# A change to a kernel

A Trainium2 kernel in raw Bass. Each change is traced through the code before it is run; then its result is given, and at the end why.

## The inputs

From the reference program:

~~~python
kernel_name = 'mk_gnn_resnorm_d1_gnn_r8_98109c'
_drawn_inputs = setup_inputs
def setup_inputs(seed: int=0):
    np.random.seed(seed)
    _w = jnp.asarray
    def _rec_inputs():
        import jax
        import jax.numpy as jnp
        _gk = jax.random.key(seed)
        x = -8.776e-05 + 1 * jax.random.normal(jax.random.fold_in(_gk, 1), (12500, 128), jnp.float32)
        src = jax.random.randint(jax.random.fold_in(_gk, 2), (400000,), 0, 12500, jnp.int32)
        dst = jnp.minimum((12500 * jax.random.uniform(jax.random.fold_in(_gk, 3), (400000,)) ** 2.0).astype(jnp.int32), 99999)
        _o = jnp.argsort(dst, stable=True)
        src = src[_o]
        dst = dst[_o]
        edge_weight = jax.random.uniform(jax.random.fold_in(_gk, 12), (400000,), jnp.float32, 0.0, 12)
        return (x, src, dst, edge_weight)
    x, src, dst, edge_weight = _rec_inputs()
    def _L0_gnn_setup():
        import jax, jax.numpy as jnp
        import numpy as np
        import math
        N_ATOMS = 5000
        HIDDEN = 128
        NUM_RBF = 50
        CUTOFF = 10.0
        N_EDGES = 80000
        key = jax.random.key(seed)
        ks = jax.random.split(key, 12)
        s = lambda fan_in: 1.0 / np.sqrt(fan_in)
        inp = {'h': jax.random.normal(ks[0], (N_ATOMS, HIDDEN), dtype=jnp.float32), 'edge_index': jax.random.randint(ks[1], (2, N_EDGES), 0, N_ATOMS, dtype=jnp.int64), 'distances': jax.random.uniform(ks[2], (N_EDGES,), dtype=jnp.float32) * 12.0, 'fw1': jax.random.uniform(ks[3], (NUM_RBF, HIDDEN), jnp.float32, -s(NUM_RBF), s(NUM_RBF)), 'fb1': jnp.zeros((HIDDEN,), jnp.float32), 'fw2': jax.random.uniform(ks[4], (HIDDEN, HIDDEN), jnp.float32, -s(HIDDEN), s(HIDDEN)), 'fb2': jnp.zeros((HIDDEN,), jnp.float32), 'pw': jax.random.uniform(ks[5], (HIDDEN, HIDDEN), jnp.float32, -s(HIDDEN), s(HIDDEN)), 'pb': jnp.zeros((HIDDEN,), jnp.float32), 'mw1': jax.random.uniform(ks[6], (HIDDEN, HIDDEN), jnp.float32, -s(HIDDEN), s(HIDDEN)), 'mb1': jnp.zeros((HIDDEN,), jnp.float32), 'mw2': jax.random.uniform(ks[7], (HIDDEN, HIDDEN), jnp.float32, -s(HIDDEN), s(HIDDEN)), 'mb2': jnp.zeros((HIDDEN,), jnp.float32)}
        return inp
    _L0_gnn_all = _L0_gnn_setup()
    _L0_gnn_in = {k: v for k, v in _L0_gnn_all.items() if k in ('fw1', 'fb1', 'fw2', 'fb2', 'pw', 'pb', 'mw1', 'mb1', 'mw2', 'mb2')}
    del _L0_gnn_all
    return {'x': x, 'src': src, 'dst': dst, 'edge_weight': edge_weight, 'L0_gnn_fw1': _L0_gnn_in['fw1'], 'L0_gnn_fb1': _L0_gnn_in['fb1'], 'L0_gnn_fw2': _L0_gnn_in['fw2'], 'L0_gnn_fb2': _L0_gnn_in['fb2'], 'L0_gnn_pw': _L0_gnn_in['pw'], 'L0_gnn_pb': _L0_gnn_in['pb'], 'L0_gnn_mw1': _L0_gnn_in['mw1'], 'L0_gnn_mb1': _L0_gnn_in['mb1'], 'L0_gnn_mw2': _L0_gnn_in['mw2'], 'L0_gnn_mb2': _L0_gnn_in['mb2']}
def setup_inputs(seed=0):
    import zlib
    import numpy as np
    out = dict(_drawn_inputs(seed))
    spreads = {'L0_gnn_fb1': (0.0, 0.8),
     'L0_gnn_fb2': (0.0, 0.346),
     'L0_gnn_pb': (0.0, 0.432),
     'L0_gnn_mb1': (0.0, 0.512),
     'L0_gnn_mb2': (0.0, 0.1)}
    factors = {'edge_weight': 4.688, 'L0_gnn_fw1': 8.0, 'L0_gnn_fw2': 7.36, 'L0_gnn_pw': 3.245}
    for name, (base, spread) in spreads.items():
        noise = np.random.default_rng([zlib.crc32(name.encode()), seed]).standard_normal(out[name].shape)
        drawn = base * np.exp(spread * noise) if base else spread * noise
        out[name] = jnp.asarray(drawn.astype(out[name].dtype))
    for name, factor in factors.items():
        out[name] = (out[name] * factor).astype(out[name].dtype)
    return out
~~~

## The kernel

This version passes the check below. Parts that the changes do not touch are left out, as marked.

~~~python
import math
from contextlib import ExitStack
import concourse.bass as bass
from concourse import mybir
F32, I32, I16, BF16 = mybir.dt.float32, mybir.dt.int32, mybir.dt.int16, mybir.dt.bfloat16
ALU, ACT, AX = mybir.AluOpType, mybir.ActivationFunctionType, mybir.AxisListType
NODES, HIDDEN, EDGES = 12500, 128, 400000
RBF, CUTOFF, EPS = 50, 10.0, 1e-5
WIDTH = CUTOFF / RBF * 0.5
P = 128
ROW_COLS = (509, 660, 660, 660, 636)
ROW_FIRST = [P * sum(ROW_COLS[:g]) for g in range(len(ROW_COLS))]
# ... lines 13 to 23 left out
MACRO = 4
UNIT = 4 * MACRO
WINDOW = 64
AGG_COLS = 12800
WIDE = 512
ALL_WINDOWS = AGG_COLS // WIDE
TILES = 564
MACROS = TILES // MACRO
GROUP_STARTS = (0, 88, 200, 316, 436, TILES)
GROUPS = len(GROUP_STARTS) - 1
GROUP_SIZES = [GROUP_STARTS[k + 1] - GROUP_STARTS[k] for k in range(GROUPS)]
UNITS = -(-TILES // UNIT)
TABLE_TILES = TILES + 2
TABLE_SLOTS = TABLE_TILES * P
FIRST_EMPTIED = P
REST_EMPTIED = TABLE_TILES - FIRST_EMPTIED
SLOT_MACROS = 4
GATHERED_TILES = max(SLOT_MACROS * MACRO, 2 * UNIT)
def group_of(m):
    k = max(g for g in range(GROUPS) if GROUP_STARTS[g] <= MACRO * m)
    return k, MACRO * m - GROUP_STARTS[k]
SHARED = ((160, 4), (304, 2), (TILES, 1))
def sharing(m):
    return next(tiles for end, tiles in SHARED if MACRO * m < end)
ADDED_BY = [0]
for _m in range(MACROS):
    ADDED_BY.append(ADDED_BY[-1] + MACRO // sharing(_m))
ALL_TILES = EDGES // P
GENERAL_TILES = 125
ALL_GROUPS = ALL_TILES // GENERAL_TILES
ALL_UNITS = P // UNIT
CHUNK = 4
SLICE_NODES = P * CHUNK
SLICES = -(-NODES // SLICE_NODES)
CHUNK_ROWS = 125
CHUNK_NODES = CHUNK_ROWS * CHUNK
CHUNKS = NODES // CHUNK_NODES
# ... lines 61 to 67 stand in the diff
FB2, MB2 = range(2)
N_BIAS = 2
CLEARED = 5
ROOT_MAGIC = 1595932665.0
ROOT_STEPS = ((0.703952253 * 2.38924456, -0.703952253), (1.5, -0.5))
COS = [(-1) ** k / math.factorial(2 * k) for k in range(9)]
N_DROP, N_SHIFT0, N_PAIR = 0, 3, 3 + max(STEPS)
N_COUNT, N_ADDRESS, N_CHECK, N_LOAD = 3, 5, 7, 15
N_SELECT, N_ANGLE, N_COSINE, N_ROWS, N_TABLES = 17, 18, 19, 20, 22
def start_of(k):
    return GROUP_STARTS[k - 1] // MACRO - 3
def slice_rows(i):
    return min(SLICE_NODES, NODES - i * SLICE_NODES) // CHUNK
def is_last(i):
    return i % CHUNKS == LAST
def in_parts(rows):
    return [(0, rows)] if rows % 16 == 0 else [(0, rows // 16 * 16), (rows // 16 * 16, rows)]
def out_parts(i):
    return in_parts(CHUNK_ROWS) if i % CHUNKS >= LAST - 2 else [(0, CHUNK_ROWS)]
def slice_transfers(i):
    return sum(len(in_parts(slice_rows(j))) for j in range(i % RING, i + 1, RING))
def out_transfers(i):
# ... lines 90 to 96 stand in the diff
    with ctx:
        def sb(name, shape, dtype=F32):
            return ctx.enter_context(nc.sbuf_tensor(name, shape, dtype))
        def sem(name):
            return ctx.enter_context(nc.semaphore(name))
        proj = nc.dram_tensor("proj_rows", (TABLE_ROWS, HIDDEN), F32).ap()
        slot_tables = nc.dram_tensor("slot_tables", (THIRDS * TABLE_SLOTS, 2), I32).ap()
        tile_dist = nc.dram_tensor("tile_dist", (UNITS * UNIT, P), F32).ap()
        edge_tiles = [a.rearrange("(t s) -> t s", s=P) for a in (edge_weight, src, dst)]
        def edge_rows(a, g):
            return a[ROW_FIRST[g]:ROW_FIRST[g] + P * ROW_COLS[g]].rearrange("(r c) -> r c", c=ROW_COLS[g])
        def table_part(c, tile, slots):
            at = c * TABLE_SLOTS + tile * P
            return slot_tables[at:at + P * slots, :].rearrange("(p s) c -> p (s c)", s=slots)
        def rows_of(table, first, rows):
            return table[first:first + CHUNK * rows, :].rearrange("(p j) f -> p (j f)", j=CHUNK)
        def slice_of(table, i):
            return rows_of(table, i * SLICE_NODES, slice_rows(i))
        def chunk_of(table, i):
            return rows_of(table, i % CHUNKS * CHUNK_NODES, CHUNK_ROWS)
        def ring_of(i, lo, hi):
            return x_ring[lo:hi, i % RING, :]
        ident = sb("ident", [P, P])
        ident_halves = ident.bitcast(BF16)
        all_ones = sb("all_ones", [P, P])
        earlier = sb("earlier", [P, P])
        iota_i = sb("iota_i", [P, WIDE], I32)
        iota_f = sb("iota_f", [P, WIDE])
# ... lines 125 to 166 left out
        before = sb("before", [P, ROW_GROUPS + 1])
        address_i = sb("address_i", [P, 1], I32)
        near_count = sb("near_count", [P, 1])
        worse = sb("worse", [P, 1])
        bad = sb("bad", [P, 1])
        pieces = [sb(f"piece{i}", [P, P, 2], I32) for i in range(THIRDS)]
        pieces_f = [piece.bitcast(F32) for piece in pieces]
        row_ids = sb("row_ids", [P, P], I32)
        row_dist = sb("row_dist", [P, P])
        row_cut = sb("row_cut", [P, P])
        row_src = sb("row_src", [P, P])
        row_dst = sb("row_dst", [P, P])
        row_int = sb("row_int", [P, 3, P], I32)
        row_a = sb("row_a", [P, P])
        row_b = sb("row_b", [P, P])
        row_min = sb("row_min", [P, 1])
        row_mins = sb("row_mins", [P, P])
        from_lead = {n: sb(f"from_lead{n}", [P, P]) for n in (4, 2)}
        reach_t = sb("reach_t", [P, P])
        reach = sb("reach", [P, 1])
        src_tab = [sb(f"src_tab{i}", [P, P], I32) for i in range(2)]
        dst_tab = [sb(f"dst_tab{i}", [P, P]) for i in range(2)]
        cut_tab = [sb(f"cut_tab{i}", [P, P]) for i in range(2)]
        base_tab = [sb(f"base_tab{i}", [1, P], I32) for i in range(2)]
        outside_i = sb("outside_i", [P, 1], I32)
        dist_bc = sb("dist_bc", [P, 2, MACRO, 2 * P])
        square = sb("square", [P, MACRO * 2 * P])
# ... lines 194 to 201 stand in the diff
        x_t = sb("x_t", [P, 2, 512])
        node_act = sb("node_act", [P, CHUNK_NODES])
        stats = sb("stats", [P, CHUNK, 6])
        mean_var = sb("mean_var", [P, RING, CHUNK, 2])
        var_eps = sb("var_eps", [P, RING, CHUNK])
        var_i = var_eps.bitcast(I32)
        root = sb("root", [P, RING, CHUNK])
        root_i = root.bitcast(I32)
        root_sq = sb("root_sq", [P, RING, CHUNK])
        rstd = sb("rstd", [P, RING, CHUNK])
        shift = sb("shift", [P, RING, CHUNK])
        def bank(name):
            return ctx.enter_context(nc.psum_tensor(name, [P, 512], F32))
        ps_h = [bank("ps_h0"), bank("ps_h1")]
        ps_w = [bank("ps_w0"), bank("ps_w1")]
        ps_sum = [bank("ps_sum0"), bank("ps_sum1")]
        ps_rows = bank("ps_rows")
        ps_node = bank("ps_node")
        def node_bank(i):
            return ps_rows if is_last(i) else ps_node
        weights_loaded = sem("weights_loaded")
        biases_loaded = sem("biases_loaded")
        pb_loaded = sem("pb_loaded")
        biases_split = sem("biases_split")
        bias_placed = sem("bias_placed")
# ... lines 227 to 256 left out
        class Pass:
            def __init__(self, name, slots):
# ... lines 259 to 266 left out
                self.rbf_ready = sem(name + "_rbf_ready")
# ... lines 268 to 271 left out
                self.msg_ready = sem(name + "_msg_ready")
                self.summed = sem(name + "_summed")
                self.added = sem(name + "_added")
        main = Pass("main", SLOT_MACROS)
# ... lines 276 to 303 left out
        def _(sp):
# ... lines 305 to 324 left out
            def load_x(i):
                for lo, hi in in_parts(slice_rows(i)):
                    sp.dma_start(ring_of(i, lo, hi), slice_of(x, i)[lo:hi, :]).then_inc(x_loaded[i % RING], 16)
            def load_unit(unit, parity, loaded, macros=MACRO):
                rows = tile_dist[bass.ds(unit * UNIT, MACRO * macros), :]
# ... lines 330 to 343 left out
            for i in range(SLICES):
                sp.wait_ge(proj_copied, i + 1)
                for lo, hi in in_parts(slice_rows(i)):
                    sp.dma_start(slice_of(proj, i)[lo:hi, :], ring_of(i, lo, hi)).then_inc(proj_stored[i % RING], 16)
# ... lines 348 to 364 left out
            def store_out(i):
# ... lines 366 to 369 left out
                for lo, hi in out_parts(i):
                    sp.dma_start(chunk_of(out, i)[lo:hi, :], ring_of(i, lo, hi)).then_inc(out_stored[i % RING], 16)
# ... lines 372 to 375 left out
            def nodes(m):
                for i in range(CHUNKS):
                    at, place = rooted(i)
                    if i < LAST - 2 and m == at + 4 + place:
# ... lines 380 to 383 left out
            for unit in range(UNITS):
                for m in range(MACRO * unit - 10, MACRO * unit - 6):
                    prepare(m + 1)
                    nodes(m)
                k = group_of(min(MACRO * unit + MACRO, MACROS) - 1)[0]
                sp.wait_ge(dist_stored, 16 * (k + 1))
                if unit >= 2:
                    sp.wait_ge(main.squared, unit)
                load_unit(unit, unit % 2, main.dist_loaded, min(MACRO, MACROS - MACRO * unit))
                if unit == 2:
                    empty_rest()
                if unit == 3:
                    for i in range(RING):
                        load_x_again(i)
            for m in range(MACRO * UNITS - 10, MACROS + 4):
                nodes(m)
            for i in range(LAST - 2, CHUNKS):
# ... lines 401 to 428 left out
        def _(pool):
# ... lines 430 to 440 left out
            step(nc.gpsimd.iota(iota_i[:, :], pattern=[[1, WIDE]], base=0, channel_multiplier=0))
            step(nc.gpsimd.tensor_copy(iota_f[:, :], iota_i[:, :]))
# ... lines 443 to 462 left out
            for i, after in enumerate(NODE_AFTER):
                last = nc.gpsimd.memset(chunk_tile[:, i:i + 1], float(P * MACRO * after))
# ... lines 465 to 497 left out
            for m in range(MACROS):
# ... lines 499 to 502 left out
                if m >= SLOT_MACROS:
                    pool.wait_ge(main.msg_ready, m - SLOT_MACROS + 1)
# ... lines 505 to 520 left out
        def _(act):
# ... lines 522 to 530 left out
            def put_bias(i):
                rows = slice_rows(i)
                nc.scalar.activation(ps_w[i % 2][0:rows, :].rearrange("p (j f) -> p j f", j=CHUNK),
                                     pb_bc[0:rows, :, :].to_broadcast([rows, CHUNK, P]), ACT.Copy)
            def zeros(n):
                return ones_cols[:, 0:WIDE].rearrange("p (a n) -> p a n", a=1).to_broadcast([P, n // WIDE, WIDE])
            act.wait_ge(const_built, 1)
            nc.scalar.activation(dist_bc[:, :, :, :].rearrange("p u m (a n) -> p (u m a) n", n=2 * P)
                                 .rearrange("p (b a) n -> p b (a n)", a=2), zeros(2 * MACRO * 2 * P), ACT.Copy,
                                 scale=0.0).then_inc(dist_cleared, 1)
            act.wait_ge(pb_loaded, 16)
            act.wait_ge(banks_marked, 1)
            for i in range(2):
                put_bias(i)
            take_turned(0)
            for i in range(SLICES):
                if i + 1 < SLICES:
                    take_turned(i + 1)
                act.wait_ge(projected, i + 1)
                rows = slice_rows(i)
                nc.scalar.activation(x_ring[0:rows, i % RING, :], ps_w[i % 2][0:rows, :], ACT.Copy)\
                  .then_inc(proj_copied, 1)
                if i + 2 < SLICES:
                    act.wait_ge(proj_copied, i + 1)
                    put_bias(i + 2)
            act.wait_ge(const_built, 4)
            act.wait_ge(biases_split, 1)
            for part in range(3):
                nc.scalar.dma_start(bias_lanes[part:part + 1, :, :], bias_parts[0:1, part, :, :])\
                  .then_inc(bias_placed, 16)
            for i in range(CLEARED):
                n = AGG_COLS // CLEARED
                nc.scalar.activation(agg[:, n * i:n * (i + 1)].rearrange("p (a n) -> p a n", n=WIDE),
                                     zeros(n), ACT.Copy, scale=0.0)\
                  .then_inc(sums_cleared, 1)
            def radial(p, unit, parity, loads, macros=MACRO):
                n = 2 * P * macros
                act.wait_ge(p.dist_loaded[parity], loads)
                nc.scalar.activation(square[:, 0:n], dist_bc[:, parity, 0:macros, :].rearrange("p m s -> p (m s)"),
                                     ACT.Square, bias=rbf_shift[:, 0:1], scale=rbf_scale[:, 0:1]).then_inc(p.squared, 1)
                act.wait_ge(p.squared, unit + 2)
                nc.scalar.activation(rbf[:, parity, 0:macros, :].rearrange("p m s -> p (m s)"), square[:, 0:n], ACT.Exp,
                                     scale=-1.0 / (2.0 * WIDTH * WIDTH)).then_inc(p.rbf_ready, 1)
            def silu(p, macro, parity):
                act.wait_ge(p.h_ready, macro + 1)
                nc.scalar.activation(act_t[:, parity, :], ps_h[parity][:, :], ACT.Silu).then_inc(p.act_ready, 1)
            def node_silu(i):
                act.wait_ge(node_h, i + 1)
                if i >= 1:
                    act.wait_ge(node_out, i)
                nc.scalar.activation(node_act[:, :].rearrange("f (j p) -> f j p", j=CHUNK),
                                     node_bank(i)[:, 0:CHUNK_NODES].rearrange("f (p j) -> f j p", j=CHUNK),
                                     ACT.Silu, bias=mb1_col[:, 0:1]).then_inc(node_act_ready, 1)
            def normalise(i):
                act.wait_ge(node_scaled, BATCH_OF[i] + 1 if i < CHUNKS else len(ROOTS) + i - CHUNKS + 1)
                for t in range(CHUNK):
                    row = ring_of(i, 0, CHUNK_ROWS)[:, t * P:(t + 1) * P]
                    last = nc.scalar.activation(row, row, ACT.Identity, scale=rstd[0:CHUNK_ROWS, i % RING, t:t + 1],
                                                bias=shift[0:CHUNK_ROWS, i % RING, t:t + 1])
                last.then_inc(node_normed, 1)
            def nodes(m):
                for i, after in enumerate(NODE_AFTER):
# ... lines 593 to 599 stand in the diff
            for m in range(MACROS):
                unit = m // MACRO + 1
                if unit < UNITS and m % MACRO == (2 if unit + 1 < UNITS else 0):
                    radial(main, unit, unit % 2, 32 * (unit // 2 + 1), min(MACRO, MACROS - MACRO * unit))
                silu(main, m, m % 2)
                nodes(m)
            for m in range(MACROS, MACROS + 4):
                nodes(m)
            node_silu(LAST)
            for i in range(LAST - 2, LAST):
                normalise(i)
            act.wait_ge(outside_ready, 1)
            outside = act.value_load(outside_i[0:1, 0:1], min_val=0, max_val=2 * P)
            with act.If(outside > 0):
                with act.Fori(0, ALL_GROUPS * ALL_UNITS) as u:
                    radial(general, u, 0, 32 * (u + 1))
                    for j in range(MACRO):
                        silu(general, u * MACRO + j, j % 2)
                for i in range(CHUNKS, 2 * CHUNKS):
                    node_silu(i)
                    if not is_last(i):
                        normalise(i)
        @block.tensor
        def _(pe):
            pe.wait_ge(const_built, 2)
            for b in ps_w:
# ... lines 626 to 639 left out
            def project(i):
                rows = slice_rows(i)
                pe.wait_ge(x_t_ready, i + 1)
                for t in range(CHUNK):
                    last = nc.tensor.matmul(ps_w[i % 2][0:rows, t * P:(t + 1) * P],
# ... lines 645 to 658 left out
            def turn_targets(k, tiles):
                m = GROUP_STARTS[k] // MACRO
                while MACRO * m < GROUP_STARTS[k + 1]:
                    n, lo = sharing(m), MACRO * m - GROUP_STARTS[k]
                    end = next(e for e, share in SHARED if share == n)
                    hi = min(end, GROUP_STARTS[k + 1]) - GROUP_STARTS[k]
                    nc.tensor.matmul(ps_rows[:, P + lo:P + hi], row_dst[0:tiles, :], ident[0:tiles, lo:hi],
                                     start=True, stop=(n == 1))
                    if n > 1:
                        nc.tensor.matmul(ps_rows[:, P + lo:P + hi], row_mins[0:tiles, :],
                                         from_lead[n][0:tiles, lo:hi], start=False, stop=True)
                    m += (hi - lo) // MACRO
            def turn_rows(p, k, tiles):
                pe.wait_ge(p.rows_ready, k + 1)
                if p is main:
                    turn_targets(k, tiles)
                else:
                    nc.tensor.transpose(ps_rows[:, P:P + tiles], row_dst[0:tiles, :], ident[0:tiles, 0:tiles])
                last = nc.tensor.transpose(ps_rows[:, 2 * P:2 * P + tiles], row_cut[0:tiles, :],
                                           ident[0:tiles, 0:tiles])
                if p is main:
                    last = nc.tensor.transpose(ps_rows[0:1, 3 * P:3 * P + tiles], row_min[0:tiles, :],
                                               ident[0:tiles, 0:tiles])
                last.then_inc(p.turned, 1)
            def first_layer(p, n, parity, units):
                pe.wait_ge(p.rbf_ready, units)
                for half in range(2):
                    last = nc.tensor.matmul(ps_h[n % 2][:, 256 * half:256 * half + 256], fw1_halves[:, half, :],
                                            rbf[:, parity, n % MACRO, :], start=True, stop=True)
                last.then_inc(p.h_ready, 1)
            def second_layer(p, macro, n):
                pe.wait_ge(p.act_ready, macro + 1)
                nc.tensor.matmul(ps_w[n % 2][:, :], one_lanes[:, 0:P], bias_rhs[:, FB2, :, :],
                                 start=True, stop=False, skip_group_check=True)
                for t in range(MACRO):
                    last = nc.tensor.matmul(ps_w[n % 2][:, t * P:(t + 1) * P], act_t[:, n % 2, t * P:(t + 1) * P],
                                            fw2_sb[:, :], start=False, stop=True, skip_group_check=True)
                last.then_inc(p.w_ready, 1)
            def sum_tiles(m):
                pe.wait_ge(main.msg_ready, m + 1)
                if m >= 2:
                    pe.wait_ge(main.added, ADDED_BY[m - 1] + 1)
                n = sharing(m)
# ... lines 702 to 709 stand in the diff
                    pe.wait_ge(outside_ready, 1)
                else:
                    pe.wait_ge(node_summed, i)
                first = i % CHUNKS * CHUNK_NODES
                nc.tensor.matmul(node_bank(i)[:, 0:CHUNK_NODES], mw1_sb[:, :], agg[:, first:first + CHUNK_NODES],
                                 start=True, stop=True).then_inc(node_h, 1)
            def node_second(i):
                pe.wait_ge(node_act_ready, i + 1)
                rows = CHUNK_ROWS
                nc.tensor.matmul(node_bank(i)[0:rows, :], one_lanes[:, 0:rows], bias_rhs[:, MB2, :, :],
                                 start=True, stop=False, skip_group_check=True)
                for t in range(CHUNK):
                    last = nc.tensor.matmul(node_bank(i)[0:rows, t * P:(t + 1) * P],
                                            node_act[:, t * rows:(t + 1) * rows], mw2_sb[:, :],
                                            start=False, stop=True, skip_group_check=True)
# ... lines 725 to 733 stand in the diff
            turn(1)
            pe.wait_ge(pw_loaded, 16)
            for i in range(SLICES):
                project(i)
                if i + 2 < SLICES:
                    turn(i + 2)
                if i == 1:
                    pe.wait_ge(const_built, 3)
                    sum_starts(0)
                if i == SLICES - 2:
                    turn_src(main, 0, GROUP_SIZES[0])
            turn_rows(main, 0, GROUP_SIZES[0])
            pe.wait_ge(weights_loaded, 16 * 8)
            pe.wait_ge(biases_ready, 1)
            def prepare(m):
                for k in range(1, GROUPS):
                    n = m - start_of(k)
                    if n == N_COUNT + 1:
                        sum_starts(k)
                    elif n == N_ANGLE + 1:
                        turn_src(main, k, GROUP_SIZES[k])
                    elif n == N_ROWS + 1:
                        turn_rows(main, k, GROUP_SIZES[k])
            for m in range(start_of(1), 0):
                prepare(m)
            for m in range(2):
                first_layer(main, m, 0, 1)
            for m in range(MACROS):
                second_layer(main, m, m)
                if m + 2 < MACROS:
                    first_layer(main, m + 2, (m + 2) // MACRO % 2, (m + 2) // MACRO + 1)
                if m >= SUM_LAG:
                    sum_tiles(m - SUM_LAG)
                prepare(m)
                nodes(m)
                if m == FLAGGED_AT + 2:
# ... lines 770 to 776 stand in the diff
            node_second(LAST)
            pe.wait_ge(outside_ready, 1)
            outside = pe.value_load(outside_i[0:1, 0:1], min_val=0, max_val=2 * P)
            with pe.If(outside > 0):
                with pe.Fori(0, ALL_GROUPS) as k:
                    turn_src(general, k, P)
                    turn_rows(general, k, P)
                    for q in range(ALL_UNITS):
                        for j in range(MACRO):
                            macro = k * (P // MACRO) + (MACRO * q + j)
                            first_layer(general, j, 0, k * ALL_UNITS + (q + 1))
                            second_layer(general, macro, j)
                            wait_apart(pe, general.msg_ready, macro + 1)
                            with pe.Fori(0, ALL_WINDOWS) as w:
# ... lines 791 to 797 stand in the diff
                pe.wait_ge(agg_done, 1)
                for i in range(CHUNKS, 2 * CHUNKS):
                    node_first(i)
                    node_second(i)
        @block.vector
        def _(dve):
            at = {"n": 0, "base": 0, "sem": dve_step}
            def step(ins):
                at["n"] += 1
                ins.then_inc(at["sem"], 1)
            def settle():
                if not isinstance(at["base"], int) or at["base"] + at["n"] > 0:
                    dve.wait_ge(at["sem"], at["base"] + at["n"])
            def done(ins):
                step(ins)
                settle()
            V = nc.vector
            for p in (main, general):
                dve.sem_inc(p.added, 1)
            dve.sem_inc(general_slots_free, 1)
            def split_biases():
                dve.wait_ge(biases_loaded, 16 * N_BIAS)
                done(V.tensor_copy(bias_parts[0:1, 0, :, :], bias_in[0:1, :, :]))
                done(V.tensor_tensor(bias_rest[0:1, :, :], bias_in[0:1, :, :], bias_parts[0:1, 0, :, :], ALU.subtract))
                done(V.tensor_copy(bias_parts[0:1, 1, :, :], bias_rest[0:1, :, :]))
                done(V.tensor_tensor(bias_rest[0:1, :, :], bias_rest[0:1, :, :], bias_parts[0:1, 1, :, :],
# ... lines 824 to 890 left out
            def mark_kept(g):
                n = KEPT[g]
                step(V.tensor_scalar(behind[:, 0:n], iota_f[:, 0:n], counts[:, g:g + 1], FAR, ALU.is_ge, ALU.mult))
                step(V.tensor_scalar(within[:, 0:n], iota_f[:, 0:n], counts[:, g:g + 1], -1.0, ALU.is_lt, ALU.mult))
# ... lines 895 to 942 left out
            def tables_src(p):
                if p is main:
# ... lines 945 to 951 left out
            def tables_angle(p):
# ... lines 953 to 957 left out
                if p is main:
# ... lines 959 to 971 left out
            def tables_rows(p, k):
                step(V.scalar_tensor_tensor(out=row_cut[:, :], in0=row_dist[:, :], scalar=CUTOFF, in1=row_a[:, :],
                                            op0=ALU.is_le, op1=ALU.mult))
                if p is main:
# ... lines 976 to 978 left out
                    done(V.tensor_scalar(row_min[:, :], row_min[:, :], float(AGG_COLS - WINDOW), None, ALU.min))
# ... lines 980 to 983 left out
                if p is main:
                    if MACRO * NODE_AFTER[0] < GROUP_STARTS[k + 1]:
# ... lines 986 to 991 left out
            def take_tables(p, k, parity, tiles):
                dve.wait_ge(p.turned, k + 1)
                step(V.tensor_copy(dst_tab[parity][:, 0:tiles], ps_rows[:, P:P + tiles]))
                step(V.tensor_copy(cut_tab[parity][:, 0:tiles], ps_rows[:, 2 * P:2 * P + tiles]))
                if p is main:
# ... lines 997 to 999 left out
                if p is main:
                    done(V.scalar_tensor_tensor(out=reach_t[:, 0:tiles], in0=cut_tab[parity][:, 0:tiles], scalar=0.0,
                                                in1=dst_tab[parity][:, 0:tiles], op0=ALU.not_equal, op1=ALU.mult))
                    done(V.tensor_reduce(reach[:, :], reach_t[:, 0:tiles], op=ALU.max, axis=AX.X))
                    done(V.tensor_scalar(reach[:, :], reach[:, :], float(WINDOW), None, ALU.is_ge))
                    done(V.tensor_tensor(bad[:, :], bad[:, :], reach[:, :], ALU.max))
            def prepare(k, n):
                if 0 <= n < 3:
                    drop_far(k, n)
                elif N_SHIFT0 <= n < N_PAIR:
                    shift_by(k, n - N_SHIFT0)
                elif n == N_PAIR:
                    pair_up(k)
                if n == N_COUNT:
                    sum_counts(k)
                elif n == N_ADDRESS:
                    address_rows(k)
                elif n == N_CHECK:
                    check_rows(k)
                    mark_kept(k)
                elif n == N_SELECT:
                    select_ids(k)
                    select_dist(k)
                elif n == N_ANGLE:
                    tables_src(main)
                    tables_angle(main)
                elif n == N_COSINE:
                    tables_cosine()
                elif n == N_ROWS:
                    take_src(main, k, k % 2, GROUP_SIZES[k])
                    tables_rows(main, k)
                elif n == N_TABLES:
                    take_tables(main, k, k % 2, GROUP_SIZES[k])
# ... lines 1033 to 1044 stand in the diff
                k, c = group_of(m)
                _, starts = nc.values_load_multi_w_load_instructions(
                    base_tab[k % 2][0:1, c:c + MACRO:sharing(m)], engines=[mybir.EngineType.DVE], min_val=0,
                    max_val=AGG_COLS - WINDOW,
                    skip_runtime_bounds_check_because="targets are not negative, and tables_rows bounds their minimum from above")
                return starts
            def add_tile(m, t, start):
                if t == 0:
                    dve.wait_ge(main.summed, m + 1)
                dve.wait_ge(main.added, ADDED_BY[m] + t + 1)
                V.tensor_tensor(agg[:, bass.ds(start, WINDOW)], agg[:, bass.ds(start, WINDOW)],
                                ps_sum[m % 2][:, WINDOW * t:WINDOW * (t + 1)], ALU.add).then_inc(main.added, 1)
            def residual(i):
                dve.wait_ge(node_out, i + 1)
                dve.wait_ge(x_again[i % RING], 16 * (i // RING + 1))
                row = ring_of(i, 0, CHUNK_ROWS)
                V.scalar_tensor_tensor(out=row, in0=row, scalar=2.0, in1=node_bank(i)[0:CHUNK_ROWS, :],
                                       op0=ALU.mult, op1=ALU.add).then_inc(node_summed, 1)
            def statistics(i):
                dve.wait_ge(node_summed, i + 1)
                for t in range(CHUNK):
                    last = V.bn_stats(stats[:, t, :], x_ring[:, i % RING, t * P:(t + 1) * P])
                done(last)
                for t in range(CHUNK):
                    last = V.bn_aggr(mean_var[:, i % RING, t, :], stats[:, t, :])
                step(last)
            def roots(first, chunks):
                of = slice(first % RING, first % RING + chunks)
                settle()
                done(V.tensor_scalar(var_eps[:, of, :], mean_var[:, of, :, 1], EPS, None, ALU.add))
                done(V.tensor_scalar(root_i[:, of, :], var_i[:, of, :], -0.5, ROOT_MAGIC, ALU.mult, ALU.add))
                for n, (a, b) in enumerate(ROOT_STEPS):
                    done(V.tensor_tensor(root_sq[:, of, :], root[:, of, :], root[:, of, :], ALU.mult))
                    done(V.scalar_tensor_tensor(out=root_sq[:, of, :], in0=root_sq[:, of, :], scalar=b,
                                                in1=var_eps[:, of, :], op0=ALU.mult, op1=ALU.mult))
                    done(V.scalar_tensor_tensor(out=rstd[:, of, :] if n else root[:, of, :], in0=root_sq[:, of, :],
                                                scalar=a, in1=root[:, of, :], op0=ALU.add, op1=ALU.mult))
                done(V.scalar_tensor_tensor(out=shift[:, of, :], in0=mean_var[:, of, :, 0], scalar=-1.0,
                                            in1=rstd[:, of, :], op0=ALU.mult, op1=ALU.mult))
                dve.sem_inc(node_scaled, 1)
            def normalise(i):
                for t in range(CHUNK):
                    row = ring_of(i, 0, CHUNK_ROWS)[:, t * P:(t + 1) * P]
                    last = V.tensor_scalar(row, row, rstd[0:CHUNK_ROWS, i % RING, t:t + 1],
                                           shift[0:CHUNK_ROWS, i % RING, t:t + 1], ALU.mult, ALU.add)
# ... lines 1090 to 1096 stand in the diff
                    if hi < LAST and m == rooted(lo)[0]:
                        roots(lo, hi - lo)
            def prepare_first():
                drop_far(0, 0)
                dve.wait_ge(const_built, 1)
                drop_far(0, 1)
                step(V.memset(before[:, 0:1], 0.0))
                drop_far(0, 2)
                dve.wait_ge(const_built, 3)
                sum_counts(0)
                build_lanes()
                build_turns()
                shift_by(0, 0)
                shift_by(0, 1)
                address_rows(0)
                mark_kept(0)
                for n in range(2, STEPS[0]):
                    shift_by(0, n)
                pair_up(0)
                build_scales()
                check_rows(0)
                split_biases()
                select_ids(0)
                tables_src(main)
                select_dist(0)
                tables_angle(main)
                take_src(main, 0, 0, GROUP_SIZES[0])
                tables_cosine()
                tables_rows(main, 0)
                take_tables(main, 0, 0, GROUP_SIZES[0])
                repeat_biases()
            prepare_first()
            for n in range(-start_of(1)):
                prepare(1, n)
# ... lines 1131 to 1137 stand in the diff
                    prepare(k, m - start_of(k))
                nodes(m)
                if m == FLAGGED_AT:
                    settle()
                    dve.sem_inc(beyond_flagged, 1)
                if m == FLAGGED_AT + 4:
                    dve.wait_ge(beyond_counted, 1)
# ... lines 1145 to 1161 stand in the diff
            residual(LAST)
            statistics(LAST)
            roots(LAST, 1)
            normalise(LAST)
            dve.wait_ge(main.added, ADDED_BY[MACROS] + 1)
            dve.sem_inc(main_over, 1)
            at["sem"], at["n"], at["base"] = general_step, 0, 0
            outside = dve.value_load(outside_i[0:1, 0:1], min_val=0, max_val=2 * P)
            with dve.If(outside > 0):
                done(V.memset(agg[:, :], 0.0))
                done(V.memset(row_dist[:, :], FAR))
                done(V.memset(row_int[:, :, :], 0))
                dve.sem_inc(general.tables_ready, 1)
                with dve.Fori(0, ALL_GROUPS) as k:
                    at["n"], at["base"] = 0, k * DVE_GENERAL_STEPS + 3
                    dve.wait_ge(general_rows_loaded, 48 * (k + 1))
                    tables_src(general)
                    tables_angle(general)
                    take_src(general, k, 0, P)
                    tables_cosine()
                    tables_rows(general, k)
                    take_tables(general, k, 0, P)
                    for q in range(ALL_UNITS):
                        for j in range(MACRO):
                            macro = k * (P // MACRO) + (MACRO * q + j)
                            messages(general, macro, j, j, 64 * (k * ALL_UNITS + (q + 1)))
                            c = UNIT * q + MACRO * j
                            done(V.tensor_copy(dst_left[:, :], dst_tab[0][:, c:c + MACRO]))
                            dve.sem_inc(paused, 1)
                            with dve.Fori(0, ALL_WINDOWS) as w:
                                now = macro * ALL_WINDOWS + w
                                for t in range(MACRO):
                                    last = V.tensor_scalar(
                                        gathered[:, UNIT + MACRO * t:UNIT + MACRO * (t + 1), :]
                                        .rearrange("p a b -> p (a b)"), iota_f[:, 0:WIDE],
# ... lines 1197 to 1200 left out
                                dve.wait_ge(general.added, now + 1)
                                V.tensor_tensor(agg[:, bass.ds(w * WIDE, WIDE)], agg[:, bass.ds(w * WIDE, WIDE)],
                                                ps_sum[0][:, 0:WIDE], ALU.add).then_inc(general.added, 1)
                                V.tensor_scalar(dst_left[:, :], dst_left[:, :], -float(WIDE), None, ALU.add)\
                                 .then_inc(wide_moved, 1)
                                dve.wait_ge(wide_moved, now + 1)
                                dve.wait_ge(general.added, now + 2)
# ... lines 1208 to 1211 left out
                for i in range(CHUNKS, 2 * CHUNKS):
                    residual(i)
                    statistics(i)
# ... lines 1215 to 1235 left out
~~~

## The check

Each version is built for the chip and then run in the instruction-level simulator with its race detector on. The run must end, and the outputs must be finite and agree with the reference within bounds. A version can fail by a data race, a semaphore race, a deadlock, NaN or inf, wrong values, a read of memory that it has not written, or a refusal by the build. The simulator fills memory that was never written with NaN and refuses most reads of bytes that still belong to an earlier tile.

## Change 1, to the kernel above

~~~diff
--- before.py
+++ after.py
@@ -61,7 +61,8 @@
 NODE_AFTER = (30, 41, 50, 57, 64, 70, 75, 80, 85, 90, 94, 98, 102, 106, 109, 113,
               116, 120, 123, 126, 129, 132, 135, 138, 141)
 LAST = CHUNKS - 1
-SUM_LAG, ADD_LAG = 1, 1
+SUM_LAG, ADD_LAG = 2, 3
+MESSAGES = 4
 ROOTS = ((0, 4), (4, 8), (8, 12), (12, 16), (16, 20), (20, 22), (22, 24), (24, 25))
 BATCH_OF = [next(b for b, (lo, hi) in enumerate(ROOTS) if lo <= i < hi) for i in range(CHUNKS)]
 RING = 8
@@ -90,7 +91,7 @@
     return sum(len(out_parts(j)) for j in range(i % RING, i + 1, RING))
 def rooted(i):
     lo, hi = ROOTS[BATCH_OF[i]]
-    return NODE_AFTER[hi - 1] + 5, i - lo
+    return NODE_AFTER[hi - 1] + 7, i - lo
 FLAGGED_AT = start_of(GROUPS - 1) + N_TABLES + 1
 def build(nc, x, src, dst, edge_weight, fw1, fb1, fw2, fb2, pw, pb, mw1, mb1, mw2, mb2, out):
     ctx = ExitStack()
@@ -194,8 +195,8 @@
         rbf = sb("rbf", [P, 2, MACRO, 2 * P])
         act_t = sb("act_t", [P, 2, 512])
         gathered = sb("gathered", [P, GATHERED_TILES, P])
-        message = sb("message", [P, 2, 512])
-        member = sb("member", [P, 2, MACRO, WINDOW])
+        message = sb("message", [P, MESSAGES, 512])
+        member = sb("member", [P, MESSAGES, MACRO, WINDOW])
         dst_left = sb("dst_left", [P, MACRO])
         agg = sb("agg", [P, AGG_COLS])
         x_ring = sb("x_ring", [P, RING, 512])
@@ -593,7 +594,7 @@
                     at, place = rooted(i)
                     if i < LAST - 2 and m == at + 3 + place:
                         normalise(i)
-                    if i < LAST and m == after + 3:
+                    if i < LAST and m == after + 4:
                         node_silu(i)
             act.wait_ge(lanes_ready, 1)
             radial(main, 0, 0, 32)
@@ -702,8 +703,8 @@
                 for t in range(MACRO):
                     at = WINDOW * (t // n)
                     last = nc.tensor.matmul(ps_sum[m % 2][:, at:at + WINDOW],
-                                            message[:, m % 2, t * P:(t + 1) * P], member[:, m % 2, t, :],
-                                            start=(t % n == 0), stop=(t % n == n - 1))
+                                            message[:, m % MESSAGES, t * P:(t + 1) * P],
+                                            member[:, m % MESSAGES, t, :], start=(t % n == 0), stop=(t % n == n - 1))
                 last.then_inc(main.summed, 1)
             def node_first(i):
                 if i == LAST:
@@ -725,9 +726,9 @@
                 last.then_inc(node_out, 1)
             def nodes(m):
                 for i, after in enumerate(NODE_AFTER[:LAST]):
-                    if m == after + 3:
+                    if m == after + 5:
                         node_second(i)
-                    if m == after + 2:
+                    if m == after + 4:
                         pe.wait_ge(main.added, ADDED_BY[after] + 1)
                         node_first(i)
             turn(0)
@@ -770,7 +771,10 @@
                     pe.wait_ge(beyond_flagged, 1)
                     nc.tensor.matmul(ps_rows[:, 0:1], all_ones[:, :], bad[:, :], start=True, stop=True)\
                       .then_inc(beyond_counted, 1)
+            sum_tiles(MACROS - 2)
             sum_tiles(MACROS - 1)
+            pe.wait_ge(main.added, ADDED_BY[NODE_AFTER[LAST - 1]] + 1)
+            node_first(LAST - 1)
             node_second(LAST - 1)
             pe.wait_ge(main.added, ADDED_BY[MACROS] + 1)
             node_first(LAST)
@@ -791,7 +795,7 @@
                                 pe.wait_ge(wide_members, macro * ALL_WINDOWS + w + 1)
                                 for t in range(MACRO):
                                     last = nc.tensor.matmul(
-                                        ps_sum[0][:, 0:WIDE], message[:, j % 2, t * P:(t + 1) * P],
+                                        ps_sum[0][:, 0:WIDE], message[:, j % MESSAGES, t * P:(t + 1) * P],
                                         gathered[:, UNIT + MACRO * t:UNIT + MACRO * (t + 1), :],
                                         start=(t == 0), stop=(t == MACRO - 1))
                                 last.then_inc(general.summed, 1)
@@ -1033,12 +1037,12 @@
             def make_member(m, t):
                 k, c = group_of(m)
                 c += t
-                V.tensor_scalar(member[:, m % 2, t, :], iota_f[:, 0:WINDOW], dst_tab[k % 2][:, c:c + 1],
+                V.tensor_scalar(member[:, m % MESSAGES, t, :], iota_f[:, 0:WINDOW], dst_tab[k % 2][:, c:c + 1],
                                 cut_tab[k % 2][:, c:c + 1], ALU.is_equal, ALU.mult)
             def messages(p, macro, n, slot, gathers):
                 dve.wait_ge(p.w_ready, macro + 1)
                 dve.wait_ge(p.gathered[slot], gathers)
-                V.tensor_tensor(message[:, n % 2, :], ps_w[n % 2][:, :],
+                V.tensor_tensor(message[:, n % MESSAGES, :], ps_w[n % 2][:, :],
                                 gathered[:, MACRO * slot:MACRO * (slot + 1), :].rearrange("p t f -> p (t f)"),
                                 ALU.mult).then_inc(p.msg_ready, 1)
             def window_starts(m):
@@ -1090,7 +1094,7 @@
                 last.then_inc(last_normed, 1)
             def nodes(m):
                 for i, after in enumerate(NODE_AFTER[:LAST - 1]):
-                    if m == after + 4:
+                    if m == after + 6:
                         residual(i)
                         statistics(i)
                 for lo, hi in ROOTS:
@@ -1131,7 +1135,6 @@
             dve.wait_ge(sums_cleared, CLEARED)
             for t in range(MACRO):
                 make_member(0, t)
-            starts = window_starts(0)
             for m in range(MACROS - 1):
                 messages(main, m, m, m % SLOT_MACROS, 64 * (m // SLOT_MACROS + 1))
                 for k in range(1, GROUPS):
@@ -1145,17 +1148,19 @@
                     done(V.tensor_copy(outside_i[:, :], ps_rows[:, 0:1]))
                     dve.sem_inc(outside_ready, 1)
                 for t in range(MACRO):
-                    if m >= 1 and t < len(before_starts):
-                        add_tile(m - 1, t, before_starts[t])
+                    if m >= ADD_LAG and t < len(starts):
+                        add_tile(m - ADD_LAG, t, starts[t])
                     make_member(m + 1, t)
-                before_starts = starts
-                starts = window_starts(m + 1)
+                if m + 1 >= ADD_LAG:
+                    starts = window_starts(m + 1 - ADD_LAG)
             m = MACROS - 1
             for t in range(MACRO):
-                add_tile(m - 1, t, before_starts[t])
+                add_tile(m - ADD_LAG, t, starts[t])
             messages(main, m, m, m % SLOT_MACROS, 64 * (m // SLOT_MACROS + 1))
-            for t in range(MACRO):
-                add_tile(m, t, starts[t])
+            for j in range(m - ADD_LAG + 1, MACROS):
+                starts = window_starts(j)
+                for t in range(MACRO):
+                    add_tile(j, t, starts[t])
             residual(LAST - 1)
             statistics(LAST - 1)
             roots(LAST - 2, 2)
~~~

### Trace

1. Hunks in order.
 - Constants: SUM_LAG 1→2, ADD_LAG 1→3, new MESSAGES=4.
 - `rooted`: offset +5→+7, used by SP, ACT and DVE.
 - Buffers: `message` and `member` go from 2 to 4 slots.
 - ACT `nodes`: `node_silu` at after+4.
 - PE `sum_tiles`: slots m%4.
 - PE `nodes`: `node_first` at after+4, `node_second` at after+5.
 - PE tail: an extra `sum_tiles(MACROS - 2)`, then an `added` wait and `node_first(LAST - 1)`.
 - General-path matmul: message slot j%4.
 - DVE `make_member` and `messages`: slots %4; `ps_w[n % 2]` keeps two banks.
 - DVE `nodes`: residual and statistics at after+6.
 - DVE main loop: adds lag by 3, `window_starts` moves later, and the drain is a loop.

2. Space: `message` grows by 2*512*4 = 4096 bytes and `member` by 2*4*64*4 = 2048, so 6144 bytes per partition. The total cannot be formed, because declarations are left out.

3. Slots of `message`. `messages(m)` writes slot m%4, last read by `sum_tiles(m-4)`. In DVE trip m-1, `add_tile(m-4, 0, ..)` waits `main.summed` ≥ m-3, which is that sum. For m=4, trip 3 waits summed ≥ 1. Closed by `dve.wait_ge(main.summed, m + 1)`.

4. Slots of `member`. `make_member(m+1, 0)` follows `add_tile(m-3, 0, ..)`, which waits summed ≥ m-2. The slot's old reader is `sum_tiles(m-3)`, the increment to m-2. For m=3: member slot 0, `sum_tiles(0)`, summed ≥ 1. Ordered. Trips 0 to 2 write fresh slots 1, 2 and 3.

5. `ps_sum` has two banks. `sum_tiles(m)` waits `added` ≥ ADDED_BY[m-1]+1, so macros up to m-2 are added and its bank is free. Trip 4 runs `sum_tiles(2)` and needs macro 0 added, which DVE trip 3 does. No circle: DVE trip 3 needs w_ready 4 (PE trip 3) and summed 1 (PE trip 2).

6. `starts`. Trip 2 evaluates `window_starts(0)`, trip 3 uses it. Trip 139 loads `window_starts(137)`, and the tail adds 137, then 138, 139 and 140. The tables survive: `take_tables` for k=2 runs at trip 19+22 = 41, while group 0 ended at macro 21.

7. Is `ps_w` still protected? `second_layer(m+1)` overwrites `ps_w[(m+1) % 2]`, last read by `messages(m-1)`. Its only own wait is `pe.wait_ge(p.act_ready, macro + 1)`. Before the change, trip m held `sum_tiles(m-1)`, whose `pe.wait_ge(main.msg_ready, m + 1)` required msg_ready ≥ m, covering message m-1. Now trip m holds `sum_tiles(m-2)`, requiring only msg_ready ≥ m-1.

8. A middle trip, m=10: `sum_tiles(8)` also waits `added` ≥ ADDED_BY[7]+1, so macro 6 is added. DVE does that in trip 9, behind `messages(9)`. The Trainium skill calls the VectorE queue strict FIFO and says the next op does not start until the pipe empties, so the read of ps_w[1] by message 9 is over. `second_layer(11)` is then ordered. The second wait covers the steady state, but only behind `if m >= 2` in `sum_tiles`, so from trip 4 onwards.

9. First trips.
 - `second_layer(2)` overwrites ps_w[0], read by message 0. PE trip 1 has no sum. It has `sum_starts(1)` (n = 1+3 = 4 = N_COUNT+1), whose wait is left out; DVE's counterpart follows message 0, so this may be ordered.
 - `second_layer(3)` overwrites ps_w[1], read by message 1. PE trip 2 has `sum_tiles(0)`: msg_ready ≥ 1 only, no `added` wait. `prepare(2)` has n=5 and does nothing on PE, and `nodes(2)` does nothing.
 - `second_layer(4)` overwrites ps_w[0], read by message 2. Trip 3 has `sum_tiles(1)`: msg_ready ≥ 2, again one short.

10. Could ACT carry the order for `second_layer(3)`? `silu(3)` waits `h_ready` ≥ 4, from `first_layer(3)` in PE trip 1. `radial` for unit 1 waits dist_loaded and squared. ACT's early `nodes` are empty. Printed SP `load_unit(1)` waits only `dist_stored`; its `prepare` calls reach n=1, ahead of DVE trip 0, and their bodies are left out. Nothing visible involves message 1. DVE reads ps_w[1] while PE may write it with `start=True`: an unordered pair on one bank, in macros 1 and 3.

11. Does the later schedule hold as well? MACROS = 564/4 = 141. `node_first(22)` runs at 135+4 = 139 and `node_second(22)` at 140, both in the PE loop. Chunk 23 would need 142, and the tail does it explicitly. `silu` and `node_silu` share trip after+4 with `node_first`; `second_layer(after+5)` comes later on PE, so no circle there.

12. DVE `nodes` covers i ≤ 22. Chunk 21: 132+6 = 138, reached. Chunk 22: 135+6 = 141, but the loop is `for m in range(MACROS - 1)`, ending at 139. The old value 135+4 = 139 was the last trip exactly. The tail calls only `residual(LAST - 1)`, which is 23, and later `residual(LAST)`. So `residual(22)` is never issued.

13. Consequence: `node_summed` receives 22 increments, from chunks 0 to 21. PE tail `node_first(23)` waits `pe.wait_ge(node_summed, i)` with i=23. DVE `residual(23)` waits `node_out` ≥ 24, which `node_second(23)` gives after that same `node_first(23)`. PE and DVE wait for ever: a certain hang, near macro 140.

14. Other items. `rooted` for (20,22) gives 132+7 = 139, reached by DVE. ACT's loop, extended to MACROS+3 = 144, reaches `node_silu(23)` at 142. General path: `wait_apart` on msg_ready precedes the next layer, and message slot j%4 matches the writer's n=j.

15. Ranking. Two faults stand. The missing `residual(22)` hangs on every schedule, but only at the end. The `ps_w` overwrite is met at macro 3, and no printed wait orders it whatever the timing. With the race detector running alongside, the early unordered bank access is expected to be reported first; the hang is the close alternative if message 1 happens to be credited as finished.

Verdict before the run: it fails with a data race (chance of passing: 2 in 100).

### Result

The version failed with a data race.

~~~text
PsumBankConflict: PSUM bank conflict (core 0): PE WRITE(ps_w1) and the earlier DVE READ(ps_w1) both use PSUM bank 3, partitions 0-31, and nothing orders them: the earlier instruction is DVE instruction #141 and engine PE is only synchronized with DVE instructions through #136.
Prior Instruction I-8295 : DVE TensorTensor wait:S[main_gathered1]>=64 out=[dt.float32@message_set+512:[[2048, 128], [1, 512]]] in=[dt.float32@ps_w1_set:[[512, 128], [1, 512]], dt.float32@gathered_set+512:[[4096, 128], [1, 512]]] op=AluOpType.mult  update:S[main_msg_ready]++1
Current Instruction I-4442 :  PE Matmult wait:S[main_act_ready]>=4 out=[dt.float32@ps_w1_set:[[512, 128], [1, 512]]] in=[dt.bfloat16@bias_rhs_set:[[1024, 128], [1, 512]], dt.bfloat16@one_lanes_set:[[128, 128], [1, 128]]] start_tensor_calc=True stop_tensor_calc=False tile_size=(128, 128) tile_position=(0, 0) 
~~~

## Trying a fix

Step 9 found it: PE I-4442 (`main_act_ready` ≥ 4, `second_layer(3)`) overwrites `ps_w1` while I-8295, message 1, DVE #141, reads it; PE knows DVE only through #136. Each `second_layer` needs message m-2 finished. Steps 12-13's missing `residual(22)`, with its statistics, must also be issued.

~~~diff
--- before.py
+++ after.py
@@ -761,4 +761,6 @@
                 first_layer(main, m, 0, 1)
             for m in range(MACROS):
+                if m >= 2:
+                    pe.wait_ge(main.msg_ready, m - 1)
                 second_layer(main, m, m)
                 if m + 2 < MACROS:
@@ -1158,4 +1160,6 @@
                 add_tile(m - ADD_LAG, t, starts[t])
             messages(main, m, m, m % SLOT_MACROS, 64 * (m // SLOT_MACROS + 1))
+            residual(LAST - 2)
+            statistics(LAST - 2)
             for j in range(m - ADD_LAG + 1, MACROS):
                 starts = window_starts(j)
~~~

For m=3 the wait asks msg_ready ≥ 2, so message 1 has finished; message m-2 depends only on the earlier layer m-2, so no circle forms. `residual(22)` waits node_out ≥ 23 from PE trip 140, which needs nothing from the drain, and supplies node_summed 23 for `node_first(23)`. No memory is added. The risk left is an order in left-out lines that the shorter lag used to give; passing is likely. Chance of passing: 87 in 100.

The patched version failed with a data race.

~~~text
RaceCondition: Single-core race (core 0)
WRITE(square) without proper synchronization with prior op READ(square) which is Activation instruction #373, but this WRITE is only synchronized with Activation instructions through #372.
Prior Instruction I-3788 : ACT Activation wait:S[main_squared]>=36 out=[dt.float32@rbf_set:[[2048, 128], [1, 1024]]] in=[dt.float32@square_set:[[1024, 128], [1, 1024]], 0, -49.99999999999999, 0] func=ActivationFunctionType.Exp  update:S[main_rbf_ready]++1
Current Instruction I-3794 : ACT Activation wait:S[main_dist_loaded1]>=576 out=[dt.float32@square_set:[[1024, 128], [1, 256]]] in=[dt.float32@dist_bc_set+1024:[[2048, 128], [1, 256]], dt.float32@rbf_shift_set:[[1, 128], [1, 1]], dt.float32@rbf_scale_set:[[1, 128], [1, 1]], 0] func=ActivationFunctionType.Square  update:S[main_squared]++1
~~~

### A second try, on top of the first

The first fault is gone: no `ps_w` conflict is reported, and another race that it hid shows. Activation I-3788 is the Exp of unit 34 (squared ≥ 36, trip 134), instruction #373, reading `square`. I-3794 is the Square of unit 35, called two trips later at 136, synchronized only through #372. `silu(135)` waits h_ready 136, from `first_layer(135)`, which uses unit 33. Formerly `node_silu(21)` at 132+3 = 135 waited node_h from `node_first(21)` in PE trip 134, behind `first_layer(136)` and its rbf_ready ≥ 35. The change to `after + 4` moved it to 136, after the Square. Units 1 to 34 start four trips apart, so `silu` covers them. A repair can make ACT wait for its previous Exp; waiting on `main.rbf_ready` states this directly and keeps the new lags.

~~~diff
--- before.py
+++ after.py
@@ -602,4 +602,5 @@
                 unit = m // MACRO + 1
                 if unit < UNITS and m % MACRO == (2 if unit + 1 < UNITS else 0):
+                    act.wait_ge(main.rbf_ready, unit)
                     radial(main, unit, unit % 2, 32 * (unit // 2 + 1), min(MACRO, MACROS - MACRO * unit))
                 silu(main, m, m % 2)
~~~

The Exp of unit 34 raises rbf_ready to 35, exactly what the Square of unit 35 now awaits. That Exp was issued earlier by ACT itself, so no circle arises, and no later increment can come before the wait. No memory is added. Drain order, `residual(22)` and the last normalisations recount well; what remains is another order that the moved node work supplied by accident, chiefly in left-out lines. Chance of passing: 85 in 100.

The patched version passed the check.

The run confirms that the patched version passes the check; it was not run on a chip. The patch cures the faults. The `msg_ready` wait adds order only up to m = 4 and the `rbf_ready` wait only at unit 35; elsewhere both repeat what holds, and no lag is given up. The `residual(22)` hunk was never tested alone. "Depends only on the earlier layer m-2" is false: `messages` also waits `p.gathered[slot]`. The `rbf_ready` wait could stand in `radial`.

## Why change 1 failed

The deciding rule, that two engines on one PSUM bank and quadrant must be ordered, comes from the message. Before the change, `sum_tiles(1)` in trip 2 waited for `msg_ready` ≥ 2; with `SUM_LAG` 2 that trip runs `sum_tiles(0)`, which waits for ≥ 1.

The second run's rule is that ACT's own issue order does not free `square`: a Square that overwrites it needs a wait showing that the previous Exp has finished.

The Trainium skill's "PSUM — Partial Sum Buffer" page agrees for the chip on the first rule: an overlap raises `PSUM_COLLISION` and spoils the read. The `start=True` matmul could also overwrite products not yet consumed. A chip can be harmed whenever that matmul and the read overlap (not run). For `square`, the only evidence is the simulator's message about two Activation instructions in issue order; no run shows that a chip would spoil data there.

The trace in hindsight. The verdict was right. Step 9 decided it, built on step 7; its `second_layer(3)` against message 1 is the reported pair. Step 8 quoted "does not start until the pipe empties" without the page's limit that a next op which is not held starts earlier; the order there rests on completion of the later add.

Step 9's `second_layer(2)` rested on left-out lines of `sum_starts`; the message names only the next pair. Step 10's doubt is settled: nothing carried the order. Steps 12 and 13 found a second fault, the missing `residual(22)`; the patched version supplies `residual(LAST - 2)`. Both failing runs ended in a race, so that hang was never seen.

The trace missed a third fault, which the second run reported: the moved `node_silu(21)` had ordered the reuse of `square` at unit 35. Step 11 recounted the moved `node_silu` calls for circles, not for the order that they had supplied.

To carry over. When a consumer stage is delayed, list every buffer whose reuse was ordered only through a wait of that stage or of another call that moves with it, and recount the first trips, where a conditional second wait does not yet apply, and the last, where the spacing differs. Recount too whether each shifted trigger still falls inside its engine's loop.
